# A change to a kernel

A Trainium2 kernel in raw Bass for eight cores. Each change is traced through the code before it is run; then its result is given, and at the end why.

## The inputs

The reference program's inputs, by name, type and shape, before any split over the cores:

~~~text
x: float32 [4, 128, 64, 160]
L0_conv_w1: float32 [128, 128]
L0_conv_b1: float32 [128]
L0_conv_g1: float32 [128]
L0_conv_be1: float32 [128]
L0_conv_m1: float32 [128]
L0_conv_v1: float32 [128]
L0_conv_off_w: float32 [27, 256, 3, 3]
L0_conv_off_b: float32 [27]
L0_conv_dcn_w: float32 [128, 128, 3, 3]
L0_conv_dcn_b: float32 [128]
L0_conv_g2: float32 [128]
L0_conv_be2: float32 [128]
L0_conv_m2: float32 [128]
L0_conv_v2: float32 [128]
L1_conv_kernel_td: float32 [128, 1, 9, 128]
L1_conv_kernel_dt: float32 [128, 1, 9, 128]
L1_conv_kernel_lr: float32 [128, 1, 9, 128]
L1_conv_kernel_rl: float32 [128, 1, 9, 128]
~~~

## The kernel

This version passes the check below.

~~~python
from contextlib import ExitStack
import numpy as np
import concourse.bass as bass
from concourse import mybir
F32 = mybir.dt.float32
I32 = mybir.dt.int32
U32 = mybir.dt.uint32
ALU = mybir.AluOpType
ACT = mybir.ActivationFunctionType
B, C, H, W = 4, 128, 64, 160
P = 128
CORES = 8
CORE_OF_IMAGE = (0, 2, 4, 6)
WP = W + 2
PADDED = (H + 2) * WP + 2
TAPS = 9
CORNERS = 4
PATCH = CORNERS * C
TABLE_W = W + 2
TABLE_ROWS = (H + 2) * TABLE_W
TR, TC = 4, 32
BLOCKS, JT = H // TR, W // TC
TILES = BLOCKS * JT
ROUNDS = 3 * TILES
BLOCK_ROUNDS = 3 * JT
OFFS = 3 * TAPS
KX = 3
STRIDE = 32
SLOTS = 3
GROUP_TAPS = 3
PAIRED = (0, 1)
SP = 4
SW = W + 2 * SP
COL = H + 2 * SP
V_STEPS, H_STEPS = H - 1, W - 1
CUT_FIRST, CUT_STEPS = 100, 11
EPS = 1e-5
STATS = H // 2
N_CONST = 2 * P + JT * 2 * TAPS + OFFS
assert TR * TC == P and C == P and JT * TAPS <= P
def shape_constants():
    c = np.zeros((P, N_CONST), np.float32)
    c[:, 0:P] = np.eye(P, dtype=np.float32)
    c[:, P:2 * P] = np.kron(np.eye(C // 4), np.full((4, 4), 0.25))
    p, tap = np.arange(P), np.arange(TAPS)
    at = np.zeros((P, JT, 2, TAPS), np.float32)
    at[:, :, 0, :] = (p // TC)[:, None, None] + (tap // 3 - 1)
    at[:, :, 1, :] = (p % TC)[:, None, None] + (np.arange(JT) * TC)[None, :, None] + (tap % 3 - 1)
    c[:, 2 * P:N_CONST - OFFS] = at.reshape(P, -1)
    for kx in range(KX):
        c[kx * STRIDE:kx * STRIDE + OFFS, N_CONST - OFFS:] = np.eye(OFFS, dtype=np.float32)
    return c
def feat_units(b):
    return range(0, 3) if b == 0 else range(2 * b + 1, min(2 * b + 3, H // 2))
def first_fill(b):
    return sum(len(feat_units(k)) + 2 for k in range(b))
def chunk_rows(b):
    return (0, TR + 2) if b == 0 else (b * TR + 2, b * TR + TR + 2)
def build(nc, x, xflip, table, consts, params, w1t, offw, offb, dcnw, sweepw, out):
    with ExitStack() as ctx:
        def sb(name, shape, dt=F32):
            return ctx.enter_context(nc.sbuf_tensor(name, shape, dt))
        def sem(name):
            return ctx.enter_context(nc.semaphore(name))
        cst = sb("cst", [P, N_CONST])
        ident, avg4 = cst[:, 0:P], cst[:, P:2 * P]
        pixel_yx = cst[:, 2 * P:N_CONST - OFFS].rearrange("p (j n) -> p j n", j=JT)
        sum_kx = cst[0:KX * STRIDE, N_CONST - OFFS:]
        prm = sb("prm", [P, 10])
        w1_sb = sb("w1_sb", [P, C])
        w1r = sb("w1r", [P, C])
        offw_sb = sb("offw_sb", [P, 6, KX * STRIDE])
        offb_sb = sb("offb_sb", [P, OFFS])
        dcn_sb = sb("dcn_sb", [P, TAPS, C])
        mean_w = sb("mean_w", [P, JT, C])
        bn = sb("bn", [P, 8])
        inv1, inv2, c1, c2 = (bn[:, k:k + 1] for k in (2, 3, 4, 5))
        c1n = sb("c1n", [P, 1])
        stat = sb("stat", [P, STATS, 6])
        mv = sb("mv", [P, 2])
        dev = sb("dev", [P, 4])
        norm = sb("norm", [P, 2, 2])
        img = sb("img", [P, H, W])
        shared = sb("shared", [P, max(PADDED, H * SW)])
        flip = shared[:, 0:PADDED]
        state = shared[:, 0:H * SW].rearrange("p (h w) -> p h w", w=SW)
        featx = sb("featx", [P, PADDED])
        out_cols = featx[:, 0:W * H].rearrange("p (w h) -> p w h", h=H)
        ysb = sb("ysb", [P, JT, TR, TC])
        base = sb("base", [P, JT, OFFS])
        off = sb("off", [P, JT, OFFS])
        fl_i = sb("fl_i", [P, JT, 2 * TAPS], I32)
        gt = sb("gt", [P, JT, 2 * TAPS])
        fl = sb("fl", [P, JT, 2 * TAPS])
        frac = sb("frac", [P, JT, 2 * TAPS])
        row_no = sb("row_no", [P, JT, TAPS])
        mask = sb("mask", [P, JT, TAPS])
        wa = sb("wa", [P, JT, TAPS])
        wb = sb("wb", [P, JT, TAPS])
        low = sb("low", [P, JT, 2 * TAPS])
        idx = sb("idx", [P, 2, JT, TAPS], U32)
        wts = sb("wts", [P, 2, JT, TAPS, CORNERS])
        inside = sb("inside", [P, P])
        inside_t = sb("inside_t", [P, 2, P])
        corners = sb("corners", [P, SLOTS, TAPS, PATCH])
        free_slot = (TILES - SLOTS) % SLOTS
        sweep_w = corners[:, free_slot].rearrange("p k n -> p (k n)").rearrange("p (s k o) -> p s k o", s=4, o=C)
        samp = sb("samp", [P, 3, GROUP_TAPS * P])
        dcn_mean = samp[:].rearrange("p u n -> p (u n)")[:, 0:JT * P].rearrange("p (j n) -> p j n", j=JT)
        pre = sb("pre", [P, 2, TR, TC])
        col = sb("col", [P, 2, COL])
        def bank(name):
            return ctx.enter_context(nc.psum_tensor(name, [P, 512], F32))
        turned = [bank(f"turned{u}") for u in range(3)]
        pacc = [bank(f"pacc{u}") for u in range(2)]
        pconv = [bank(f"pconv{u}") for u in range(2)]
        poff = bank("poff")
        psmall, pinside = pacc[1], poff[:, 2 * P:3 * P]
        const_in = sem("const_in")
        w1_in = sem("w1_in")
        offw_in = sem("offw_in")
        dcn_in = sem("dcn_in")
        sweep_w_in = [sem(f"sweep_w_in{s}") for s in range(4)]
        x_in = [sem(f"x_in{b}") for b in range(BLOCKS)]
        flip_in = [sem(f"flip_in{b}") for b in range(BLOCKS)]
        zeroed = sem("zeroed")
        bn_step = sem("bn_step")
        bn_root = sem("bn_root")
        stats_done = sem("stats_done")
        gn_step = sem("gn_step")
        avg_mm = sem("avg_mm")
        gn_root = sem("gn_root")
        norm_ready = sem("norm_ready")
        w1_scaled = sem("w1_scaled")
        c1_mm = sem("c1_mm")
        c1_ready = sem("c1_ready")
        dcn_scaled = sem("dcn_scaled")
        mean_mm = sem("mean_mm")
        mean_kept = sem("mean_kept")
        mean_turned = sem("mean_turned")
        mean_ready = sem("mean_ready")
        flip_ready = sem("flip_ready")
        conv_mm = sem("conv_mm")
        conv_kept = sem("conv_kept")
        off_mm = sem("off_mm")
        calc = sem("calc")
        off_ready = sem("off_ready")
        mask_ready = sem("mask_ready")
        idx_ready = sem("idx_ready")
        wts_ready = sem("wts_ready")
        inside_ready = sem("inside_ready")
        inside_mm = sem("inside_mm")
        inside_kept = sem("inside_kept")
        fetched = [[sem(f"fetched{s}_{u}") for u in range(3)] for s in range(SLOTS)]
        scaled = sem("scaled")
        blended = sem("blended")
        turn_mm = sem("turn_mm")
        samp_ready = sem("samp_ready")
        acc_mm = sem("acc_mm")
        acc_done = sem("acc_done")
        pre_ready = sem("pre_ready")
        pre_sum = sem("pre_sum")
        mid_ready = sem("mid_ready")
        pads_zero = sem("pads_zero")
        state_norm = sem("state_norm")
        row_mm = sem("row_mm")
        row_ready = sem("row_ready")
        col_mm = sem("col_mm")
        col_ready = sem("col_ready")
        col_kept = sem("col_kept")
        out_ready = sem("out_ready")
        out_saved = sem("out_saved")
        BLENDS = TAPS * (CORNERS - 1)
        FLIP_AT, FEATS_AT, HALF_AT, SUM_AT, ROWS_AT, WEIGHTS_AT, TURN_AT = 0, 0, (2, 4), 7, 8, 10, 11
        def tile_at(t):
            return divmod(t, JT)
        def pixels(image, t):
            b, j = tile_at(t)
            return image[:, b * TR:(b + 1) * TR, j * TC:(j + 1) * TC]
        def padded_rows(a, r0, r1):
            return a[:, r0 * WP:r1 * WP].rearrange("p (r w) -> p r w", w=WP)[:, :, 1:1 + W]
        def feat_bank(b, n):
            return turned[n] if b == 0 else pconv[n % 2]
        cuts = [*range(W, 16, -16), 16, 4, 0]
        stores = [(lo, hi) for hi, lo in zip(cuts, cuts[1:])]
        def row_of(sweep, t):
            return t + 1 if sweep == 0 else H - 2 - t
        def row_part(n, part):
            cut = CUT_FIRST - SP * (n % CUT_STEPS)
            return (0, cut) if part == 0 else (cut, W)
        def parts_needed(n, part):
            return 2 * n if part or n % CUT_STEPS == 0 else 2 * n - 1
        def col_of(sweep, t):
            return t + 1 if sweep == 2 else W - 2 - t
        norm_rows = [(0, 2), (2, 4), *((r, r + 4) for r in range(4, H, 4))]
        norm_waits = {1: 1, 2: 2, 4: 3, 8: len(norm_rows)}
        block = ctx.enter_context(nc.Block())
        @block.sync
        def _(sp):
            for b in range(BLOCKS):
                sp.dma_start(img[:, b * TR:(b + 1) * TR, :], x[:, b * TR:(b + 1) * TR, :]).then_inc(x_in[b], 16)
                if b == 0:
                    sp.dma_start(cst[:], consts).then_inc(const_in, 16)
                    sp.dma_start(prm[:], params).then_inc(const_in, 16)
                    sp.dma_start(offb_sb[:], offb.partition_broadcast(P)).then_inc(const_in, 16)
            sp.dma_start(w1_sb[:], w1t).then_inc(w1_in, 16)
            for b in range(BLOCKS):
                r0, r1 = chunk_rows(b)
                end = PADDED if b == BLOCKS - 1 else r1 * WP
                sp.dma_start(flip[:, r0 * WP:end], xflip[:, r0 * WP:end]).then_inc(flip_in[b], 16)
                if b == 0:
                    sp.dma_start(offw_sb[:], offw).then_inc(offw_in, 16)
                if b == 1:
                    sp.dma_start(dcn_sb[:], dcnw).then_inc(dcn_in, 16)
            sp.wait_ge(turn_mm, 3 * (TILES - SLOTS + 1))
            sp.wait_ge(fetched[(TILES - 1) % SLOTS][2], 16 * GROUP_TAPS * ((TILES - 1) // SLOTS + 1))
            for s in range(4):
                sp.dma_start(sweep_w[:, s], sweepw[:, s]).then_inc(sweep_w_in[s], 16)
            for n, (lo, hi) in enumerate(stores):
                sp.wait_ge(out_ready, W - lo)
                sp.dma_start(out[:, lo:hi, :], out_cols[:, lo:hi, :]).then_inc(out_saved, 16)
            sp.wait_ge(out_saved, 16 * len(stores))
        @block.gpsimd
        def _(pool):
            pool.memset(featx[:], 0.0).then_inc(zeroed, 1)
            for t in range(TILES):
                b, j = tile_at(t)
                s = t % SLOTS
                if j == 0:
                    pool.wait_ge(idx_ready, b + 1)
                for k in range(TAPS):
                    u = k // GROUP_TAPS
                    if t >= SLOTS and k % GROUP_TAPS == 0:
                        pool.wait_ge(turn_mm, 3 * (t - SLOTS) + u + 1)
                    pool.indirect_dma_start(
                        out=corners[:, s, k, :], out_offset=None, in_=table,
                        in_offset=bass.IndirectOffsetOnAxis(ap=idx[:, b % 2, j, k:k + 1], axis=0)).then_inc(fetched[s][u], 16)
            pool.wait_ge(conv_mm, first_fill(BLOCKS))
            pool.memset(state[:, :, 0:SP], 0.0).then_inc(pads_zero, 1)
            pool.memset(state[:, :, SP + W:SW], 0.0).then_inc(pads_zero, 1)
            pool.wait_ge(mid_ready, TILES)
            for n in range(W):
                w = W - 1 - n
                pool.wait_ge(col_ready, H_STEPS + 1 + n)
                pool.tensor_tensor(out_cols[:, w, :], img[:, :, w], col[:, (H_STEPS + n) % 2, SP:SP + H], ALU.add).then_inc(out_ready, 1)
        @block.tensor
        def _(pe):
            def group_average(n):
                for k in range(2):
                    pe.wait_ge(gn_step, 5 * n + 1 + 2 * k)
                    src = mv[:, 0:1] if k == 0 else dev[:, 1:2]
                    pe.matmul(psmall[:, k:k + 1], avg4, src, start=True, stop=True).then_inc(avg_mm, 1)
            def feats(b):
                n = first_fill(b)
                for i, unit in enumerate(feat_units(b)):
                    if b:
                        pe.wait_ge(conv_kept, n + i - 1)
                    pe.matmul(feat_bank(b, n + i)[:, 0:2 * W], w1r[:], img[:, 2 * unit:2 * unit + 2, :].rearrange("p r w -> p (r w)"),
                              start=True, stop=True).then_inc(conv_mm, 1)
            def offset_half(b, i, sources=(0, 1)):
                n = first_fill(b) + len(feat_units(b)) + i
                if 0 in sources:
                    pe.wait_ge(flip_ready, b + 1)
                if 1 in sources:
                    pe.wait_ge(conv_kept, n - i)
                for k in range(6):
                    if k // 3 in sources:
                        src = (flip, featx)[k // 3]
                        at = (b * TR + 2 * i + k % 3) * WP
                        mm = pe.matmul(pconv[n % 2][0:KX * STRIDE, 0:2 * WP], offw_sb[:, k, :], src[:, at:at + 2 * WP],
                                       start=(k == 0), stop=(k == 5))
                if 1 in sources:
                    mm.then_inc(conv_mm, 1)
            def keep_clock_up(n):
                for _ in range(n):
                    pe.matmul(poff[:, 0:2 * P], ident, cst[:, 0:2 * P], start=True, stop=True)
            def offsets(b):
                pe.wait_ge(conv_kept, first_fill(b + 1))
                if b:
                    pe.wait_ge(inside_kept, b)
                for j in range(JT):
                    mm = pe.matmul(poff[:, j * OFFS:(j + 1) * OFFS], ysb[0:KX * STRIDE, j].rearrange("p r c -> p (r c)"),
                                   sum_kx, start=True, stop=True)
                mm.then_inc(off_mm, 1)
            def turn_inside(b):
                pe.wait_ge(inside_ready, b + 1)
                pe.transpose(pinside, inside[:], ident).then_inc(inside_mm, 1)
            def turn(t, u):
                pe.wait_ge(blended, BLENDS * t + 9 * (u + 1))
                if t:
                    pe.wait_ge(samp_ready, 3 * (t - 1) + u + 1)
                elif u < 2:
                    pe.wait_ge(mean_ready, 2)
                for k in range(GROUP_TAPS):
                    mm = pe.transpose(turned[u][:, k * P:(k + 1) * P], corners[:, t % SLOTS, GROUP_TAPS * u + k, 0:C], ident)
                mm.then_inc(turn_mm, 1)
            def product(t, u):
                b, j = tile_at(t)
                acc = pacc[t % 2][:, 0:P]
                if u == 0:
                    if t >= 2:
                        pe.wait_ge(pre_ready, t - 1)
                    if j == 0:
                        pe.wait_ge(inside_kept, b + 1)
                    pe.matmul(acc, mean_w[:, j, :], inside_t[:, b % 2, :], start=True, stop=False)
                pe.wait_ge(samp_ready, 3 * t + u + 1)
                for k in range(GROUP_TAPS):
                    mm = pe.matmul(acc, dcn_sb[:, GROUP_TAPS * u + k, :], samp[:, u, k * P:(k + 1) * P],
                                   start=False, stop=(u == 2 and k == GROUP_TAPS - 1))
                mm.then_inc(acc_mm, 1)
            pe.wait_ge(const_in, 48)
            pe.wait_ge(x_in[BLOCKS - 8], 16)
            keep_clock_up(10)
            group_average(0)
            pe.wait_ge(norm_ready, 1)
            pe.wait_ge(w1_in, 16)
            pe.matmul(psmall[:, 2:3], w1_sb[:], norm[:, 0, 1:2], start=True, stop=True).then_inc(c1_mm, 1)
            pe.wait_ge(w1_scaled, 1)
            feats(0)
            pe.wait_ge(offw_in, 16)
            for source in range(2):
                for i in range(2):
                    offset_half(0, i, (source,))
            offsets(0)
            pe.wait_ge(dcn_in, 16)
            for k in range(TAPS):
                mm = pe.matmul(psmall[:, 4 + k:5 + k], dcn_sb[:, k, :], norm[:, 0, 1:2], start=True, stop=True)
            mm.then_inc(mean_mm, 1)
            pe.wait_ge(mean_kept, 1 + JT)
            for j in range(JT):
                mm = pe.transpose(turned[j // 4][:, (j % 4) * P:(j % 4 + 1) * P], dcn_mean[:, j, :], ident)
            mm.then_inc(mean_turned, 1)
            pe.wait_ge(dcn_scaled, 1)
            turn_inside(0)
            for g in range(ROUNDS + 2):
                b, at = divmod(g, BLOCK_ROUNDS)
                if g >= 2:
                    product(*divmod(g - 2, 3))
                if b + 1 < BLOCKS:
                    if at == FEATS_AT:
                        feats(b + 1)
                    if at in HALF_AT:
                        offset_half(b + 1, HALF_AT.index(at))
                    if at == SUM_AT:
                        offsets(b + 1)
                    if at == TURN_AT:
                        turn_inside(b + 1)
                if g < ROUNDS:
                    turn(*divmod(g, 3))
            keep_clock_up(4)
            group_average(1)
            keep_clock_up(2)
            pe.wait_ge(pads_zero, 2)
            pe.wait_ge(state_norm, 1)
            for sweep in range(2):
                pe.wait_ge(sweep_w_in[sweep], 16)
                for t in range(V_STEPS):
                    n = sweep * V_STEPS + t
                    prev = row_of(sweep, t - 1)
                    for part in range(2):
                        lo, hi = row_part(n, part)
                        if n:
                            pe.wait_ge(row_ready, parts_needed(n, part))
                        for k in range(TAPS):
                            for half in (slice(0, C // 2), slice(C // 2, C)):
                                mm = pe.matmul(turned[part][half, 0:hi - lo], sweep_w[:, sweep, k, half],
                                               state[:, prev, lo + k:hi + k], start=(k == 0), stop=(k == TAPS - 1))
                        mm.then_inc(row_mm, 1)
            for sweep in range(2, 4):
                pe.wait_ge(sweep_w_in[sweep], 16)
                for t in range(H_STEPS):
                    n = (sweep - 2) * H_STEPS + t
                    pe.wait_ge(col_ready, n + 1)
                    for k in range(TAPS):
                        for half in (slice(0, C // 2), slice(C // 2, C)):
                            mm = pe.matmul(turned[n % 2][half, 0:H], sweep_w[:, sweep, k, half], col[:, n % 2, k:k + H],
                                           start=(k == 0), stop=(k == TAPS - 1))
                    mm.then_inc(col_mm, 1)
                    pe.matmul(pacc[0][0:C // 2, 0:P], ident[:, 0:C // 2], ident, start=True, stop=True)
        @block.scalar
        def _(act):
            def root(n):
                act.wait_ge(gn_step, 5 * n + 4)
                act.activation(dev[:, 3:4], dev[:, 2:3], ACT.Sqrt).then_inc(gn_root, 1)
            def normalize_flip(b):
                r0, r1 = chunk_rows(b)
                rows = padded_rows(flip, max(r0, 1), min(r1, H + 1))
                act.wait_ge(flip_in[b], 16)
                act.activation(rows, rows, ACT.Identity, bias=norm[:, 0, 1:2], scale=norm[:, 0, 0:1]).then_inc(flip_ready, 1)
            def keep_feats(b):
                n = first_fill(b)
                for i, unit in enumerate(feat_units(b)):
                    act.wait_ge(conv_mm, n + i + 1)
                    act.activation(padded_rows(featx, 2 * unit + 1, 2 * unit + 3),
                                   feat_bank(b, n + i)[:, 0:2 * W].rearrange("p (r w) -> p r w", w=W),
                                   ACT.Identity, bias=c1n[:], scale=inv1).then_inc(conv_kept, 1)
            def keep_half(b, i):
                n = first_fill(b) + len(feat_units(b)) + i
                if b:
                    act.wait_ge(off_mm, b)
                act.wait_ge(conv_mm, n + 1)
                for kx in range(KX):
                    part = slice(kx * STRIDE, (kx + 1) * STRIDE)
                    rows = pconv[n % 2][part, 0:2 * WP].rearrange("p (r w) -> p r w", w=WP)[:, :, kx:kx + W]
                    op = act.copy(ysb[part, :, 2 * i:2 * i + 2, :].rearrange("p j r c -> p r j c"),
                                  rows.rearrange("p r (j c) -> p r j c", c=TC))
                op.then_inc(conv_kept, 1)
            def masks(b):
                act.wait_ge(off_ready, b + 1)
                if b:
                    act.wait_ge(inside_ready, b)
                act.activation(mask[:], off[:, :, 2 * TAPS:OFFS], ACT.Sigmoid).then_inc(mask_ready, 1)
            def keep_inside(b):
                act.wait_ge(inside_mm, b + 1)
                act.copy(inside_t[:, b % 2, :], pinside).then_inc(inside_kept, 1)
            def scale_corner(t, u):
                b, j = tile_at(t)
                s = t % SLOTS
                if j == 0 and u == 0:
                    act.wait_ge(wts_ready, b + 1)
                act.wait_ge(fetched[s][u], 16 * GROUP_TAPS * (t // SLOTS + 1))
                for k in range(GROUP_TAPS * u, GROUP_TAPS * (u + 1)):
                    for c in range(2 if u in PAIRED else 1):
                        corner = corners[:, s, k, c * C:(c + 1) * C]
                        op = act.activation(corner, corner, ACT.Copy, scale=wts[:, b % 2, j, k, c:c + 1])
                op.then_inc(scaled, 1)
            def keep_samples(t, u):
                act.wait_ge(turn_mm, 3 * t + u + 1)
                if t:
                    act.wait_ge(acc_mm, 3 * (t - 1) + u + 1)
                act.copy(samp[:, u], turned[u][:, 0:GROUP_TAPS * P]).then_inc(samp_ready, 1)
            def batch_norm(t):
                act.wait_ge(acc_mm, 3 * t + 3)
                if t >= 2:
                    act.wait_ge(mid_ready, t - 1)
                act.activation(pre[:, t % 2].rearrange("p r w -> p (r w)"), pacc[t % 2][:, 0:P],
                               ACT.Identity, bias=c2, scale=inv2).then_inc(pre_ready, 1)
            act.wait_ge(bn_step, 1)
            act.activation(bn[:, 6:8], bn[:, 0:2], ACT.Sqrt).then_inc(bn_root, 1)
            root(0)
            act.wait_ge(norm_ready, 1)
            act.wait_ge(zeroed, 2)
            normalize_flip(0)
            act.wait_ge(c1_ready, 1)
            keep_feats(0)
            keep_half(0, 0)
            keep_half(0, 1)
            masks(0)
            act.wait_ge(mean_turned, 1)
            for u in range(2):
                n = min(4, JT - 4 * u)
                act.copy(mean_w[:, 4 * u:4 * u + n, :].rearrange("p j o -> p (j o)"), turned[u][:, 0:n * P]).then_inc(mean_ready, 1)
            keep_inside(0)
            scale_corner(0, 0)
            scale_corner(0, 1)
            for g in range(ROUNDS + 3):
                b, at = divmod(g, BLOCK_ROUNDS)
                if 1 <= g <= ROUNDS:
                    keep_samples(*divmod(g - 1, 3))
                if g % 3 == 2 and g >= 5:
                    batch_norm(g // 3 - 1)
                if b + 1 < BLOCKS:
                    if at == FLIP_AT:
                        normalize_flip(b + 1)
                    if at == FEATS_AT + 1:
                        keep_feats(b + 1)
                    for i in range(2):
                        if at == HALF_AT[i] + 2:
                            keep_half(b + 1, i)
                    if at == ROWS_AT + 1:
                        masks(b + 1)
                    if at == TURN_AT + 2:
                        keep_inside(b + 1)
                if g + 2 < ROUNDS:
                    scale_corner(*divmod(g + 2, 3))
            root(1)
            act.wait_ge(norm_ready, 2)
            for r0, r1 in norm_rows:
                act.activation(state[:, r0:r1, SP:SP + W], img[:, r0:r1, :], ACT.Identity,
                               bias=norm[:, 1, 1:2], scale=norm[:, 1, 0:1]).then_inc(state_norm, 1)
            for t in range(H_STEPS):
                act.wait_ge(col_ready, t + 2)
                act.copy(state[:, :, SP + col_of(2, t)], col[:, (t + 1) % 2, SP:SP + H]).then_inc(col_kept, 1)
        @block.vector
        def _(dve):
            def group_norm(n):
                s0 = 5 * n
                dve.wait_ge(stats_done, STATS * (n + 1))
                dve.bn_aggr(mv[:], stat[:].rearrange("p n s -> p (n s)")).then_inc(gn_step, 1)
                dve.wait_ge(gn_step, s0 + 1)
                dve.wait_ge(avg_mm, 2 * n + 1)
                dve.tensor_tensor(dev[:, 0:1], mv[:, 0:1], psmall[:, 0:1], ALU.subtract).then_inc(gn_step, 1)
                dve.wait_ge(gn_step, s0 + 2)
                dve.scalar_tensor_tensor(out=dev[:, 1:2], in0=dev[:, 0:1], scalar=dev[:, 0:1], in1=mv[:, 1:2],
                                         op0=ALU.mult, op1=ALU.add).then_inc(gn_step, 1)
                dve.wait_ge(avg_mm, 2 * n + 2)
                dve.tensor_scalar(dev[:, 2:3], psmall[:, 1:2], EPS, None, ALU.add).then_inc(gn_step, 1)
                dve.wait_ge(gn_root, n + 1)
                dve.reciprocal(norm[:, n, 0:1], dev[:, 3:4]).then_inc(gn_step, 1)
                dve.wait_ge(gn_step, s0 + 5)
                dve.scalar_tensor_tensor(out=norm[:, n, 1:2], in0=psmall[:, 0:1], scalar=-1.0, in1=norm[:, n, 0:1],
                                         op0=ALU.mult, op1=ALU.mult).then_inc(norm_ready, 1)
            links = [0]
            def link(op):
                links[0] += 1
                op.then_inc(calc, 1)
                dve.wait_ge(calc, links[0])
            ys, xs = slice(0, TAPS), slice(TAPS, 2 * TAPS)
            def row_numbers(b):
                y0 = float(b * TR)
                dve.wait_ge(off_mm, b + 1)
                link(dve.tensor_tensor(off[:], poff[:, 0:JT * OFFS].rearrange("p (j n) -> p j n", j=JT), base[:], ALU.add))
                dve.tensor_scalar(off[:, :, ys], off[:, :, ys], -1.0 - y0, H - y0, ALU.max, ALU.min)
                dve.tensor_scalar(off[:, :, xs], off[:, :, xs], -1.0, float(W), ALU.max, ALU.min).then_inc(off_ready, 1)
                dve.wait_ge(off_ready, b + 1)
                at = off[:, :, 0:2 * TAPS]
                link(dve.tensor_copy(fl_i[:], at))
                link(dve.tensor_copy(fl[:], fl_i[:]))
                link(dve.tensor_tensor(gt[:], fl[:], at, ALU.is_gt))
                link(dve.tensor_tensor(fl[:], fl[:], gt[:], ALU.subtract))
                dve.tensor_tensor(frac[:], at, fl[:], ALU.subtract)
                link(dve.scalar_tensor_tensor(out=row_no[:], in0=fl[:, :, ys], scalar=float(TABLE_W), in1=fl[:, :, xs],
                                              op0=ALU.mult, op1=ALU.add))
                dve.tensor_scalar(idx[:, b % 2], row_no[:], float((b * TR + 1) * TABLE_W + 1), None, ALU.add).then_inc(idx_ready, 1)
            def patch_weights(b):
                dve.wait_ge(mask_ready, b + 1)
                w = wts[:, b % 2]
                fy, fx = frac[:, :, ys], frac[:, :, xs]
                link(dve.tensor_tensor(wa[:], fx, mask[:], ALU.mult))
                link(dve.tensor_tensor(wb[:], mask[:], wa[:], ALU.subtract))
                dve.tensor_tensor(w[:, :, :, 3], fy, wa[:], ALU.mult)
                link(dve.tensor_tensor(w[:, :, :, 1], fy, wb[:], ALU.mult))
                dve.tensor_tensor(w[:, :, :, 2], wa[:], w[:, :, :, 3], ALU.subtract)
                dve.tensor_tensor(w[:, :, :, 0], wb[:], w[:, :, :, 1], ALU.subtract).then_inc(wts_ready, 1)
            def inside_weights(b):
                y0 = float(b * TR)
                if b:
                    dve.wait_ge(inside_mm, b)
                dve.tensor_scalar(low[:, :, ys], off[:, :, ys], -1.0, H - y0, ALU.mult, ALU.add)
                link(dve.tensor_scalar(low[:, :, xs], off[:, :, xs], -1.0, float(W), ALU.mult, ALU.add))
                dve.scalar_tensor_tensor(out=gt[:, :, ys], in0=off[:, :, ys], scalar=1.0 + y0, in1=low[:, :, ys], op0=ALU.add, op1=ALU.min)
                link(dve.scalar_tensor_tensor(out=gt[:, :, xs], in0=off[:, :, xs], scalar=1.0, in1=low[:, :, xs], op0=ALU.add, op1=ALU.min))
                link(dve.scalar_tensor_tensor(out=low[:, :, ys], in0=gt[:, :, ys], scalar=1.0, in1=mask[:], op0=ALU.min, op1=ALU.mult))
                dve.scalar_tensor_tensor(out=inside[:, 0:JT * TAPS].rearrange("p (j k) -> p j k", j=JT), in0=gt[:, :, xs], scalar=1.0,
                                         in1=low[:, :, ys], op0=ALU.min, op1=ALU.mult).then_inc(inside_ready, 1)
            def blend(t, u):
                b, j = tile_at(t)
                dve.wait_ge(scaled, 3 * t + u + 1)
                if u in PAIRED:
                    taps = corners[:, t % SLOTS, GROUP_TAPS * u:GROUP_TAPS * (u + 1), :]
                    dve.tensor_tensor(taps[:, :, 0:C], taps[:, :, 0:C], taps[:, :, C:2 * C], ALU.add).then_inc(blended, GROUP_TAPS)
                for c in range(2 if u in PAIRED else 1, CORNERS):
                    for k in range(GROUP_TAPS):
                        if c > 1:
                            dve.wait_ge(blended, BLENDS * t + 9 * u + 3 * (c - 2) + k + 1)
                        tap = corners[:, t % SLOTS, GROUP_TAPS * u + k, :]
                        dve.scalar_tensor_tensor(out=tap[:, 0:C], in0=tap[:, c * C:(c + 1) * C],
                                                 scalar=wts[:, b % 2, j, GROUP_TAPS * u + k, c:c + 1], in1=tap[:, 0:C],
                                                 op0=ALU.mult, op1=ALU.add).then_inc(blended, 1)
            def finish_tile(t):
                rows = padded_rows(featx, tile_at(t)[0] * TR + 1, tile_at(t)[0] * TR + 1 + TR)
                cols = slice(tile_at(t)[1] * TC, (tile_at(t)[1] + 1) * TC)
                dve.wait_ge(pre_ready, t + 1)
                dve.tensor_tensor(pre[:, t % 2], pre[:, t % 2], rows[:, :, cols], ALU.add).then_inc(pre_sum, 1)
                dve.wait_ge(pre_sum, t + 1)
                dve.scalar_tensor_tensor(out=pixels(img, t), in0=pre[:, t % 2], scalar=0.0, in1=pixels(img, t),
                                         op0=ALU.max, op1=ALU.add).then_inc(mid_ready, 1)
            def block_stats(b):
                for i in range(2):
                    n = 2 * b + i
                    dve.bn_stats(stat[:, n, :], img[:, 2 * n:2 * n + 2, :].rearrange("p r w -> p (r w)")).then_inc(stats_done, 1)
            dve.memset(inside[:], 0.0)
            dve.memset(dcn_mean[:], 0.0)
            dve.memset(col[:], 0.0).then_inc(zeroed, 1)
            dve.wait_ge(const_in, 48)
            pr = prm[:].rearrange("p (l v) -> p l v", v=5)
            dve.tensor_scalar(bn[:, 0:2], pr[:, :, 4], EPS, None, ALU.add).then_inc(bn_step, 1)
            dve.wait_ge(bn_root, 1)
            dve.reciprocal(bn[:, 0:2], bn[:, 6:8]).then_inc(bn_step, 1)
            dve.wait_ge(bn_step, 2)
            dve.tensor_tensor(bn[:, 2:4], bn[:, 0:2], pr[:, :, 1], ALU.mult)
            dve.tensor_tensor(bn[:, 6:8], pr[:, :, 0], pr[:, :, 3], ALU.subtract).then_inc(bn_step, 1)
            dve.wait_ge(bn_step, 3)
            for l in range(2):
                dve.scalar_tensor_tensor(out=bn[:, 4 + l:5 + l], in0=bn[:, 6 + l:7 + l], scalar=bn[:, 2 + l:3 + l],
                                         in1=pr[:, l, 2:3], op0=ALU.mult, op1=ALU.add).then_inc(bn_step, 1)
            dve.tensor_copy(base[:], offb_sb[:].unsqueeze(1).to_broadcast([P, JT, OFFS])).then_inc(bn_step, 1)
            dve.wait_ge(bn_step, 6)
            dve.tensor_tensor(base[:, :, 0:2 * TAPS], base[:, :, 0:2 * TAPS], pixel_yx, ALU.add).then_inc(bn_step, 1)
            dve.wait_ge(bn_step, 7)
            for b in range(BLOCKS):
                dve.wait_ge(x_in[b], 16)
                block_stats(b)
            group_norm(0)
            dve.wait_ge(norm_ready, 1)
            dve.wait_ge(w1_in, 16)
            dve.tensor_scalar(w1r[:], w1_sb[:], norm[:, 0, 0:1], None, ALU.mult).then_inc(w1_scaled, 1)
            dve.wait_ge(c1_mm, 1)
            dve.scalar_tensor_tensor(out=c1n[:], in0=psmall[:, 2:3], scalar=inv1, in1=c1, op0=ALU.mult, op1=ALU.add).then_inc(c1_ready, 1)
            row_numbers(0)
            patch_weights(0)
            inside_weights(0)
            dve.wait_ge(mean_mm, 1)
            dve.tensor_scalar(dcn_sb[:], dcn_sb[:], norm[:, 0, 0:1], None, ALU.mult).then_inc(dcn_scaled, 1)
            dve.tensor_copy(mean_w[:, 0, 0:TAPS], psmall[:, 4:4 + TAPS]).then_inc(mean_kept, 1)
            dve.wait_ge(mean_kept, 1)
            for j in range(JT):
                dve.tensor_copy(dcn_mean[:, j, j * TAPS:(j + 1) * TAPS], mean_w[:, 0, 0:TAPS]).then_inc(mean_kept, 1)
            for g in range(ROUNDS + 4):
                b, at = divmod(g, BLOCK_ROUNDS)
                if g % 3 == 0 and g >= 6:
                    finish_tile(g // 3 - 2)
                if b + 1 < BLOCKS:
                    if at == ROWS_AT:
                        row_numbers(b + 1)
                    if at == WEIGHTS_AT:
                        patch_weights(b + 1)
                        inside_weights(b + 1)
                if b and at == 4:
                    dve.wait_ge(mid_ready, JT * b)
                    block_stats(b - 1)
                if g < ROUNDS:
                    blend(*divmod(g, 3))
            dve.wait_ge(mid_ready, TILES)
            block_stats(BLOCKS - 1)
            group_norm(1)
            for sweep in range(2):
                for t in range(V_STEPS):
                    n = sweep * V_STEPS + t
                    if sweep == 0 and row_of(sweep, t) in norm_waits:
                        dve.wait_ge(state_norm, norm_waits[row_of(sweep, t)])
                    for part in range(2):
                        lo, hi = row_part(n, part)
                        row = state[:, row_of(sweep, t), SP + lo:SP + hi]
                        dve.wait_ge(row_mm, 2 * n + part + 1)
                        dve.scalar_tensor_tensor(out=row, in0=turned[part][:, 0:hi - lo], scalar=0.0, in1=row,
                                                 op0=ALU.max, op1=ALU.add).then_inc(row_ready, 1)
            dve.wait_ge(row_ready, 4 * V_STEPS)
            dve.tensor_copy(col[:, 0, SP:SP + H], state[:, :, SP]).then_inc(col_ready, 1)
            for sweep in range(2, 4):
                for t in range(H_STEPS):
                    n = (sweep - 2) * H_STEPS + t
                    dve.wait_ge(col_mm, n + 1)
                    if sweep == 2 and t >= 2:
                        dve.wait_ge(col_kept, t - 1)
                    if sweep == 3:
                        if t == 0:
                            dve.wait_ge(col_kept, H_STEPS)
                        else:
                            dve.wait_ge(out_ready, t)
                    dve.scalar_tensor_tensor(out=col[:, (n + 1) % 2, SP:SP + H], in0=turned[n % 2][:, 0:H], scalar=0.0,
                                             in1=state[:, :, SP + col_of(sweep, t)], op0=ALU.max, op1=ALU.add).then_inc(col_ready, 1)
def patches(image):
    full = np.zeros((H + 3, W + 3, C), np.float32)
    full[1:1 + H, 1:1 + W] = image.transpose(1, 2, 0)
    rows = [full[dy:dy + H + 2, dx:dx + W + 2] for dx in range(2) for dy in range(2)]
    return np.concatenate(rows, -1).reshape(TABLE_ROWS, PATCH)
def kernel(x, L0_conv_w1, L0_conv_b1, L0_conv_g1, L0_conv_be1, L0_conv_m1, L0_conv_v1, L0_conv_off_w, L0_conv_off_b,
           L0_conv_dcn_w, L0_conv_dcn_b, L0_conv_g2, L0_conv_be2, L0_conv_m2, L0_conv_v2, L1_conv_kernel_td,
           L1_conv_kernel_dt, L1_conv_kernel_lr, L1_conv_kernel_rl):
    import concourse.bacc as bacc
    from concourse.bass_utils import run_bass_kernel_spmd
    order = np.concatenate([np.arange(0, 2 * TAPS, 2), np.arange(1, 2 * TAPS, 2), np.arange(2 * TAPS, OFFS)])
    offw = np.zeros((C, 2, 3, KX, STRIDE), np.float32)
    offw[..., :OFFS] = np.asarray(L0_conv_off_w)[order].reshape(OFFS, 2, C, 3, KX).transpose(2, 1, 3, 4, 0)
    weights = {
        "params": np.stack([np.asarray(a) for a in (
            L0_conv_b1, L0_conv_g1, L0_conv_be1, L0_conv_m1, L0_conv_v1,
            L0_conv_dcn_b, L0_conv_g2, L0_conv_be2, L0_conv_m2, L0_conv_v2)], 1),
        "w1t": np.asarray(L0_conv_w1).T,
        "offw": offw.reshape(C, 6, KX * STRIDE),
        "offb": np.asarray(L0_conv_off_b)[order],
        "dcnw": np.asarray(L0_conv_dcn_w).reshape(C, C, TAPS).transpose(1, 2, 0),
        "sweepw": np.stack([np.asarray(a)[:, 0].transpose(2, 1, 0) for a in (
            L1_conv_kernel_td, L1_conv_kernel_dt, L1_conv_kernel_lr, L1_conv_kernel_rl)], 1),
    }
    weights = {f"in_{k}": np.ascontiguousarray(a) for k, a in weights.items()}
    consts = {"in_consts": shape_constants()}
    x = np.asarray(x)
    images = []
    for im in range(B):
        flipped = x[im, :, :, ::-1]
        padded = np.zeros((C, PADDED), np.float32)
        padded[:, :(H + 2) * WP].reshape(C, H + 2, WP)[:, 1:1 + H, 1:1 + W] = flipped
        images.append({"in_x": np.ascontiguousarray(x[im]), "in_xflip": padded, "in_table": patches(flipped)})
    used = [{**images[im], **consts, **weights} for im in range(B)]
    spare = {k: consts.get(k, np.zeros_like(a)) for k, a in used[0].items()}
    in_maps = [used[CORE_OF_IMAGE.index(c)] if c in CORE_OF_IMAGE else spare for c in range(CORES)]
    nc = bacc.Bacc("TRN2", target_bir_lowering=False, num_devices=CORES)
    def given(name):
        a = used[0][f"in_{name}"]
        return nc.dram_tensor(f"in_{name}", a.shape, mybir.dt.from_np(a.dtype), kind="ExternalInput").ap()
    args = [given(n) for n in ("x", "xflip", "table", "consts", "params", "w1t", "offw", "offb", "dcnw", "sweepw")]
    out = nc.dram_tensor("out_0", (C, W, H), F32, kind="ExternalOutput").ap()
    build(nc, *args, out)
    r = run_bass_kernel_spmd(nc, in_maps, core_ids=list(range(CORES)))
    return np.stack([np.asarray(r.results[c]["out_0"]).transpose(0, 2, 1) for c in CORE_OF_IMAGE])
~~~

## The check

Each version is built for the chip and then run in the instruction-level simulator with its race detector on. The run must end, and the outputs must be finite and agree with the reference within bounds. A version can fail by a data race, a semaphore race, a deadlock, NaN or inf, wrong values, a read of memory that it has not written, or a refusal by the build. The simulator fills memory that was never written with NaN and refuses most reads of bytes that still belong to an earlier tile.

## Change 1, to the kernel above

~~~diff
--- before.py
+++ after.py
@@ -36,7 +36,8 @@
 CUT_FIRST, CUT_STEPS = 100, 11
 EPS = 1e-5
 STATS = H // 2
-N_CONST = 2 * P + JT * 2 * TAPS + OFFS
+N_CONST = 2 * P + JT * 2 * TAPS + OFFS + 1
+SPARE_ROWS, SPARE_AT = 8, 1 << 18
 assert TR * TC == P and C == P and JT * TAPS <= P
 def shape_constants():
     c = np.zeros((P, N_CONST), np.float32)
@@ -46,9 +47,9 @@
     at = np.zeros((P, JT, 2, TAPS), np.float32)
     at[:, :, 0, :] = (p // TC)[:, None, None] + (tap // 3 - 1)
     at[:, :, 1, :] = (p % TC)[:, None, None] + (np.arange(JT) * TC)[None, :, None] + (tap % 3 - 1)
-    c[:, 2 * P:N_CONST - OFFS] = at.reshape(P, -1)
+    c[:, 2 * P:N_CONST - OFFS - 1] = at.reshape(P, -1)
     for kx in range(KX):
-        c[kx * STRIDE:kx * STRIDE + OFFS, N_CONST - OFFS:] = np.eye(OFFS, dtype=np.float32)
+        c[kx * STRIDE:kx * STRIDE + OFFS, N_CONST - OFFS - 1:N_CONST - 1] = np.eye(OFFS, dtype=np.float32)
     return c
 def feat_units(b):
     return range(0, 3) if b == 0 else range(2 * b + 1, min(2 * b + 3, H // 2))
@@ -64,8 +65,9 @@
             return ctx.enter_context(nc.semaphore(name))
         cst = sb("cst", [P, N_CONST])
         ident, avg4 = cst[:, 0:P], cst[:, P:2 * P]
-        pixel_yx = cst[:, 2 * P:N_CONST - OFFS].rearrange("p (j n) -> p j n", j=JT)
-        sum_kx = cst[0:KX * STRIDE, N_CONST - OFFS:]
+        pixel_yx = cst[:, 2 * P:N_CONST - OFFS - 1].rearrange("p (j n) -> p j n", j=JT)
+        sum_kx = cst[0:KX * STRIDE, N_CONST - OFFS - 1:N_CONST - 1]
+        table_at = cst[:, N_CONST - 1:]
         prm = sb("prm", [P, 10])
         w1_sb = sb("w1_sb", [P, C])
         w1r = sb("w1r", [P, C])
@@ -234,7 +236,8 @@
                         pool.wait_ge(turn_mm, 3 * (t - SLOTS) + u + 1)
                     pool.indirect_dma_start(
                         out=corners[:, s, k, :], out_offset=None, in_=table,
-                        in_offset=bass.IndirectOffsetOnAxis(ap=idx[:, b % 2, j, k:k + 1], axis=0)).then_inc(fetched[s][u], 16)
+                        in_offset=bass.IndirectOffsetOnAxis(ap=idx[:, b % 2, j, k:k + 1], axis=0),
+                        bounds_check=TABLE_ROWS - 1, oob_is_err=False).then_inc(fetched[s][u], 16)
             pool.wait_ge(conv_mm, first_fill(BLOCKS))
             pool.memset(state[:, :, 0:SP], 0.0).then_inc(pads_zero, 1)
             pool.memset(state[:, :, SP + W:SW], 0.0).then_inc(pads_zero, 1)
@@ -521,7 +524,7 @@
                 dve.tensor_tensor(frac[:], at, fl[:], ALU.subtract)
                 link(dve.scalar_tensor_tensor(out=row_no[:], in0=fl[:, :, ys], scalar=float(TABLE_W), in1=fl[:, :, xs],
                                               op0=ALU.mult, op1=ALU.add))
-                dve.tensor_scalar(idx[:, b % 2], row_no[:], float((b * TR + 1) * TABLE_W + 1), None, ALU.add).then_inc(idx_ready, 1)
+                dve.tensor_scalar(idx[:, b % 2], row_no[:], table_at, float((b * TR + 1) * TABLE_W + 1), ALU.add, ALU.add).then_inc(idx_ready, 1)
             def patch_weights(b):
                 dve.wait_ge(mask_ready, b + 1)
                 w = wts[:, b % 2]
@@ -684,7 +687,10 @@
         padded[:, :(H + 2) * WP].reshape(C, H + 2, WP)[:, 1:1 + H, 1:1 + W] = flipped
         images.append({"in_x": np.ascontiguousarray(x[im]), "in_xflip": padded, "in_table": patches(flipped)})
     used = [{**images[im], **consts, **weights} for im in range(B)]
-    spare = {k: consts.get(k, np.zeros_like(a)) for k, a in used[0].items()}
+    spare_consts = shape_constants()
+    spare_consts[:, -1] = np.where(np.arange(P) % SPARE_ROWS == 0, 0, SPARE_AT)
+    consts_of_spare = {"in_consts": spare_consts}
+    spare = {k: consts_of_spare.get(k, np.zeros_like(a)) for k, a in used[0].items()}
     in_maps = [used[CORE_OF_IMAGE.index(c)] if c in CORE_OF_IMAGE else spare for c in range(CORES)]
     nc = bacc.Bacc("TRN2", target_bir_lowering=False, num_devices=CORES)
     def given(name):
~~~

### Trace

1. The hunks, in order.
- Constants: `N_CONST` grows by one column, from 373 to 374, and `SPARE_ROWS, SPARE_AT = 8, 1 << 18` are new.
- `shape_constants`: the bounds of the pixel and `sum_kx` columns are counted one column further back from `N_CONST`, and the last column stays zero.
- Views of `cst`: `pixel_yx` and `sum_kx` get the new bounds, and `table_at` is the last column.
- Gather: `bounds_check=TABLE_ROWS - 1, oob_is_err=False` is added to each `indirect_dma_start` into `corners`.
- `row_numbers`: the write of `idx` adds `table_at` and then the old immediate.
- Host: the spare cores get `in_consts` whose last column is 0 on every eighth partition and 262144 elsewhere.

2. Column layout of `cst`. The two 128-column matrices fill 0..255, and `pixel_yx` is 256 up to 374 - 27 - 1 = 346. That is 90 = 5 * 18 columns, so the reshape to `j=JT` holds. `sum_kx` covers 346..372, 27 columns, and `table_at` is column 373. The host writes the same bounds, so all the views agree. The dram tensor takes its shape from `used[0]`, which also has 374 columns.

3. SBUF space. The large tensors per partition are `img` 40960, `shared` 43008, `featx` 42776 and `corners` 55296, together 182040 bytes.
- Weights and constants: `cst` 1496, `prm` 40, `w1_sb` and `w1r` 1024, `offw_sb` 2304, `offb_sb` 108, `dcn_sb` 4608, `mean_w` 2560, together 12140.
- Statistics: `bn`, `c1n`, `stat`, `mv`, `dev` and `norm` come to 844.
- Offset work: `ysb` 2560, `base` and `off` 1080, four arrays of 360 make 1440, four of 180 make 720, `low` 360, `idx` 360, `wts` 1440, together 7960.
- The rest: `inside` and `inside_t` 1536, `samp` 4608, `pre` 1024, `col` 576, together 7744.

The total is 210728. The Trainium skill's SBUF page gives about 208 KiB usable, which leaves about 2,000. The growth is 4 bytes, so space is no obstacle.

4. Is the new `tensor_scalar` legal? `table_at` is a `[P, 1]` fp32 operand in SBUF starting at partition 0, and the second scalar is an immediate. The VectorE page allows a per-partition scalar operand beside an fp32 immediate. Both inputs start in quadrant 0. `row_no` is completed by `link(...)`, which increments `calc` and waits. `table_at` arrives with the `cst` DMA, and VectorE passed `dve.wait_ge(const_in, 48)`, the full count of three DMAs, long before. No race arises there.

5. Do the used cores keep their indices? Their last column is zero, so the sum is unchanged. The y clamp in block terms runs from -1 - y0 to 64 - y0, and x runs from -1 to 160. After adding `(b*TR+1)*162 + 1` the extremes are 0 and 65 * 162 + 161 = 10691. `TABLE_ROWS - 1` is 66 * 162 - 1 = 10691. If the bound is inclusive, as the `- 1` suggests, no row is dropped on cores 0, 2, 4 and 6. All values lie below 2^24 and are exact.

6. What index do the spare cores form? Inputs and weights are zero, so the offsets are zero and `base` is the pixel position. For b = 0, partition 1, the sum is a number under 10692 plus 262144, well past the bound. For partition 0 and partition 8 it is in range. A middle block, b = 8, gives the same split, as does b = 15. Thus 16 partitions gather and 112 are out of bounds in every one of the 80 * 9 gathers. 272835 rows of 2048 bytes is under 2^32, so the offset does not wrap back in range.

7. Does the dropped row hang a waiter? `scale_corner` waits `16 * GROUP_TAPS * (t // SLOTS + 1)`: 48 at t = 0, 48 * 14 at t = 39, 48 * 27 at t = 79. Each DMA still carries `.then_inc(fetched[s][u], 16)`. `oob_is_err=False` asks that a bad index be no error. The printed lines give no sign that the increment is lost, though the Trainium skill does not say how a skipped row counts. No deadlock is forecast.

8. What do the dropped rows leave in `corners`? Question: did anything write partitions 1..7 of slot 0 before the first read? The memsets are of `featx`, `inside`, `dcn_mean`, `col` and the pads of `state`. `sweep_w` aliases a slot of `corners`, but its DMA waits for `turn_mm` at 3 * 78 and comes at the end. `corners` itself has no memset. Its only earlier writers are the gathers, which skip these rows, so the bytes are unwritten.

9. Who reads them? At t = 0, u = 0 ScalarE runs `act.activation(corner, corner, ACT.Copy, scale=wts[...])` over all 128 partitions. On partition 1 of a spare core the input is the NaN fill. A weight of 0.5 or of 0 leaves NaN. `blend` adds it into `taps[:, :, 0:C]`, and `pe.transpose` against `ident` carries it to `turned`. The products spread it over `pacc`, and a max with zero in `finish_tile` is no sound cure. Slots 1 and 2 follow at t = 1 and t = 2; at t = 3 the same partitions are again skipped.

10. Does it stay out of the result? The return line stacks only `CORE_OF_IMAGE`, so the spare outputs are never compared. But `run_bass_kernel_spmd` is given `in_maps` for all eight cores. A run that watches values on the way meets NaN on cores 1, 3, 5 and 7. Only a check confined to the used cores would miss it. The index path is not poisoned, since `off` comes from `featx` and `flip`, not `corners`.

11. Are the other users of `cst` disturbed? `keep_clock_up` reads columns 0..255 only, and `offsets` reads `sum_kx` on 96 partitions, still the three identities. Queue order and buffer reuse are unchanged.

12. Weighing. The used cores compute the same values, and layout, space, operands and waits hold. The one fault is on the spare cores: `corners` is read on 112 partitions where the bounds check suppresses the only write. It is met on every schedule at the first `scale_corner`. The skipped rows hold the NaN fill, and the forecast is NaN on the way, ahead of a reported unwritten read. The remaining doubt is whether the check looks at spare cores at all.

Verdict before the run: it produces NaN or inf (chance of passing: 30 in 100).

### Result

The version produced NaN or inf.

~~~text
NonfiniteError: corners has 14336 nan elements, 87.5%
~~~

## Trying a fix

Steps 8 and 9 found it. The 14336 NaNs are 112 partitions times C = 128 elements, 87.5% of one `corner` operand: the rows that `bounds_check` skips on a spare core. `corners` needs finite contents, ordered before the first gather, since later rounds skip the same partitions.

~~~diff
--- before.py
+++ after.py
@@ -226,4 +226,5 @@
         def _(pool):
             pool.memset(featx[:], 0.0).then_inc(zeroed, 1)
+            pool.memset(corners[:].rearrange("p s k n -> p (s k n)"), 0.0).then_inc(zeroed, 1)
             for t in range(TILES):
                 b, j = tile_at(t)
@@ -443,5 +444,5 @@
             root(0)
             act.wait_ge(norm_ready, 1)
-            act.wait_ge(zeroed, 2)
+            act.wait_ge(zeroed, 3)
             normalize_flip(0)
             act.wait_ge(c1_ready, 1)
~~~

All three slots hold zeros before use. ScalarE waits for all three increments of `zeroed`; its later `conv_kept` leads through `off_mm` and `idx_ready` to the first gather, so the memset cannot race with it. Skipped rows stay zero through scaling and blending. No space is added. The remaining risks are a second fault behind the NaN, such as an exclusive bound dropping row 10691 on a used core, and both look small. Chance of passing: 90 in 100.

The patched version passed the check.

The run confirms that the zeros end the NaN and that the wait order holds in the simulator; the patched version was not run on a chip. It does not show that the bound is inclusive at 10691. The patch cures the fault and keeps the whole change. It orders more than it must: `normalize_flip(0)` now waits for the memset of `corners`, which it does not need. A separate semaphore awaited before the gathers would spare that.

## Why change 1 failed

The deciding rule is the checker's: memory never written holds the NaN fill, and a row that the gather's `bounds_check` skips keeps it for the full-width read to meet. In the first kernel the same reads were safe because every index was in range, so each gather filled all 128 partitions before `fetched` let `scale_corner` read them. Zero is also the right content, since the spare table is all zeros and a skipped row then holds what a fetch would have brought.

On a chip only the checker's objection remains: the used cores add 0 and stay in range, no core reads another, and the spare outputs are dropped by `for c in CORE_OF_IMAGE`. How a chip counts a skipped row was not run.

The trace in hindsight. The forecast was right. Step 8 decided it by finding that no memset or DMA reaches the skipped rows of `corners` before the read, and step 9 named the reader. Step 7 rested on a guess about the increment of a skipped row; the passing run of the patched version settles that the waits were met in the simulator. Step 10 left open whether spare cores are watched; they are, since only they hold `SPARE_AT`.

To carry over. When a gather gains a bounds check that drops rows silently, find which partitions it skips on each core, spare ones included, and who wrote those destination bytes before the full-width read.
